# A change to a kernel

A Trainium2 kernel in raw Bass. Each change is traced through the code before it is run; then its result is given, and at the end why.

## The inputs

From the reference program:

~~~python
kernel_name = 'mk_gnn_preln_d4_gnn_r8_d9ea29'
~~~

The reference program's inputs, by name, type and shape:

~~~text
x: float32 [12500, 64]
src: int32 [200000]
dst: int32 [200000]
edge_attr_8: float32 [200000, 8]
L0_gnn_pp_W1: float32 [64, 64]
L0_gnn_pp_b1: float32 [64]
L0_gnn_pp_W2: float32 [64, 64]
L0_gnn_pp_b2: float32 [64]
L0_gnn_pi_W1: float32 [128, 64]
L0_gnn_pi_b1: float32 [64]
L0_gnn_pi_W2: float32 [64, 64]
L0_gnn_pi_b2: float32 [64]
L0_gnn_pi_W3: float32 [64, 512]
L0_gnn_ii_W1: float32 [64, 64]
L0_gnn_ii_b1: float32 [64]
L0_gnn_ii_W2: float32 [64, 64]
L0_gnn_ii_b2: float32 [64]
L1_gnn_W1: float32 [64, 64]
L1_gnn_W2: float32 [64, 64]
L1_gnn_W3: float32 [64, 64]
L3_gnn_eps: float32 []
L3_gnn_W1: float32 [64, 64]
L3_gnn_b1: float32 [64]
L3_gnn_W2: float32 [64, 64]
L3_gnn_b2: float32 [64]
~~~

## The kernel

This version passes the check below. Parts that the changes do not touch are left out, as marked.

~~~python
import numpy as np
import concourse.bass as bass
from concourse import mybir
from contextlib import ExitStack
F32 = mybir.dt.float32
F16 = mybir.dt.float16
F8 = mybir.dt.float8e4
I32 = mybir.dt.int32
U8 = mybir.dt.uint8
ALU = mybir.AluOpType
ACT = mybir.ActivationFunctionType
AX = mybir.AxisListType
P = 128
D = 64
NB = 8
N_NODES = 12500
N_EDGES = 200000
TILES = -(-N_NODES // P)
NP = TILES * P
TAIL = N_NODES - (TILES - 1) * P
GROUPS = 7
GT = TILES // GROUPS
GC = GT * P
BANKS = 4
BC = GC // BANKS
LO = 2048.0
A_BYTES = GROUPS * NP * GC
KC = 2
CHUNKS = TILES // KC
SLOTS = 7
W = P
ET = 8
EG = ET * P
STEPS = 98
EGROUPS = 2 * STEPS
ETILES = EGROUPS * ET
EP = ETILES * P
SPAN = -(-N_EDGES // P)
SHIFTS = 7 * GROUPS
KW = SPAN + 2 * SHIFTS
SC = 16
SCOLS = SC * STEPS
LAYERS = 7
class Chain:
    def __init__(self, eng, sem, start=0):
        self.eng, self.sem, self.start, self.n = eng, sem, start, 0
    def mark(self, ins):
        ins.then_inc(self.sem, 1)
        self.n += 1
    def wait(self):
        self.eng.wait_ge(self.sem, self.start + self.n)
    def __call__(self, ins):
        self.mark(ins)
        self.wait()
def centre_and_scale(nc, ch, x, xc, sq, small, out, var_ready, root_ready, n):
    wide = [P, GT, D]
    s1, mean, s2, rstd = (small[:, i, :] for i in range(4))
    ch(nc.vector.tensor_reduce(out=s1, in_=x, op=ALU.add, axis=AX.X))
    ch(nc.vector.tensor_scalar(mean, s1, -1.0 / D, None, ALU.mult))
    ch(nc.vector.tensor_tensor(xc, x, mean.unsqueeze(2).to_broadcast(wide), ALU.add))
    ch(nc.vector.scalar_tensor_tensor(out=sq, in0=xc, scalar=1.0 / D, in1=xc, op0=ALU.mult, op1=ALU.mult))
    nc.vector.tensor_reduce(out=s2, in_=sq, op=ALU.add, axis=AX.X).then_inc(var_ready, 1)
    ch.eng.wait_ge(root_ready, n)
    ch(nc.vector.reciprocal(rstd, s2))
    return nc.vector.scalar_tensor_tensor(out=out, in0=xc, scalar=0.0,
                                          in1=rstd.unsqueeze(2).to_broadcast(wide), op0=ALU.max, op1=ALU.mult)
def split(nc, ch, v, table, tmp):
    ch(nc.vector.tensor_copy(table[:, :, 0:D], v))
    ch(nc.vector.tensor_tensor(tmp, v, table[:, :, 0:D], ALU.subtract))
    return nc.vector.tensor_scalar(table[:, :, D:2 * D], tmp, LO, None, ALU.mult)
def build(nc, w, out, debug=None):
    x, srcT, dstT, src_row, dst_row, basisT = (w[n] for n in ("x", "srcT", "dstT", "src_row", "dst_row", "basisT"))
    A = nc.dram_tensor("counts", (A_BYTES,), U8, kind="Internal").ap()
    Us = nc.dram_tensor("u_source", (NP, 2 * D), F32, kind="Internal").ap()
    Ud = nc.dram_tensor("u_target", (NP + W, 2 * D), F32, kind="Internal").ap()
    A_cells = A.rearrange("(n a) -> n a", a=1)
    A_blocks = A.rearrange("(g p k c) -> g p k c", g=GROUPS, p=P, k=TILES)
    A_flat = A.rearrange("(p n) -> p n", p=P)
    with ExitStack() as ctx:
        sb = lambda n, s, d: ctx.enter_context(nc.sbuf_tensor(n, s, d))
        sem = lambda n: ctx.enter_context(nc.semaphore(n))
        T = {}
        T["x"] = sb("x_sb", [P, TILES, D], F32)
        T["ident"] = sb("ident", [P, P], F32)
        T["M"] = sb("M_sb", [P, 4, D], F32)
        T["c2"] = sb("c2", [P, 1], F32)
        T["iib1"] = sb("iib1", [P, D], F32)
        T["ones"] = sb("ones", [1, P], F32)
        T["nodeid"] = sb("nodeid", [P, EGROUPS], F32)
        T["eps"] = sb("eps", [P, 1], F32)
        T["deg"] = sb("deg", [P, TILES], F32)
        T["iota_w"] = sb("iota_w", [P, W], F32)
        with ExitStack() as edge:
            esb = lambda n, s, d: edge.enter_context(nc.sbuf_tensor(n, s, d))
            T["srcT"] = esb("srcT_sb", [P, ETILES + ET], I32)
            T["dloc"] = esb("dloc", [P, ETILES], F32)
            T["cell"] = esb("cell", [P, SCOLS + ET], I32)
            T["count"] = esb("count", [P, SCOLS + ET], F8)
            zero = esb("zero", [P, 12544], U8)
            zeroed = sem("zeroed")
            T["zeroed"] = zeroed
            prepare(nc, ctx, T, A_flat, zero, zeroed, x, srcT, dstT, src_row, dst_row, w, Us, Ud)
            T["aggT"] = esb("aggT", [D + 1, NP + W], F32)
            T["zero"] = zero
            edges(nc, ctx, T, A_cells, Us, Ud, w)
            after_edges(nc, T, w)
        dense(nc, T, A_blocks, w, out)
def prepare(nc, ctx, T, A_flat, zero, zeroed, x, srcT, dstT, src_row, dst_row, w, Us, Ud):
    with ExitStack() as c:
        sb = lambda n, s, d: c.enter_context(nc.sbuf_tensor(n, s, d))
        ps = lambda n, s: c.enter_context(nc.psum_tensor(n, s, F32))
        sem = lambda n: c.enter_context(nc.semaphore(n))
# ... lines 113 to 117 left out
        dT = sb("dT", [P, ETILES], I32)
        base_row = sb("base_row", [1, EGROUPS], F32)
        base_bc = sb("base_bc", [P, EGROUPS], F32)
        iota_i = sb("iota_i", [P, W + 1], I32)
        iota_p = sb("iota_p", [P, 1], F32)
# ... lines 123 to 135 left out
        S = {n: sem("p_" + n) for n in (
# ... lines 137 to 140 left out
        def _(sp):
            sp.dma_start(x_sb[:, 0:TILES - 1, :], x[0:(TILES - 1) * P, :].rearrange("(k p) d -> p k d", p=P)).then_inc(S["x"], 16)
            sp.wait_ge(S["zinit"], 2)
            sp.dma_start(x_sb[0:TAIL, TILES - 1, :], x[(TILES - 1) * P:N_NODES, :]).then_inc(S["x"], 16)
            for r, t in ((src_row, sA), (dst_row, dA)):
                lap = bass.AP(tensor=r.tensor, offset=r.offset, ap=[[SPAN, P], [1, KW]])
                sp.dma_start(t[:, :], lap).then_inc(S["keys"], 16)
            sp.dma_start(T["srcT"][:, 0:ETILES], srcT).then_inc(S["srcT"], 16)
            sp.dma_start(dT[:, :], dstT).then_inc(S["dT"], 16)
            with sp.Fori(0, GROUPS) as g:
                sp.wait_ge(S["tb_ev"], 4 * g + 4)
                sp.dma_start(Us.rearrange("(k p) d -> p k d", p=P)[:, bass.ds(g * GT, GT), :], us[:, :, :, :].rearrange("p k h d -> p k (h d)")).then_inc(S["st"], 16)
                sp.dma_start(Ud[0:NP, :].rearrange("(k p) d -> p k d", p=P)[:, bass.ds(g * GT, GT), :], ud[:, :, :, :].rearrange("p k h d -> p k (h d)")).then_inc(S["st"], 16)
            sp.dma_start(Ud[NP:NP + W, :], x_sb[:, 0:2, :].rearrange("p k d -> p (k d)")).then_inc(S["st"], 16)
            sp.wait_ge(S["st"], 16 * (2 * GROUPS + 1))
            sp.wait_ge(S["srcT"], 16)
        @blk.gpsimd
        def _(pool):
            nc.gpsimd.memset(zero[:, :], 0).then_inc(S["zinit"], 1)
            nc.gpsimd.memset(x_sb[:, TILES - 1, :], 0.0).then_inc(S["zinit"], 1)
            nc.gpsimd.memset(ident[:, :], 0.0).then_inc(S["id0"], 1)
            pool.wait_ge(S["id0"], 1)
            pool.affine_select(out=ident[:, :], in_=ident[:, :], compare_op=ALU.not_equal, fill=1.0,
                               base=0, pattern=[[-1, P]], channel_multiplier=1).then_inc(S["ident"], 1)
            nc.gpsimd.iota(iota_i[:, 0:W], pattern=[[1, W]], base=0, channel_multiplier=0).then_inc(S["iotas"], 1)
            nc.gpsimd.iota(iota_i[:, W:W + 1], pattern=[[0, 1]], base=0, channel_multiplier=1).then_inc(S["iotas"], 1)
            pool.wait_ge(S["zinit"], 2)
            pool.wait_ge(S["x"], 32)
            pool.wait_ge(S["keys"], 32)
            pool.wait_ge(S["dT"], 16)
            width = zero.shape[1]
            with pool.Fori(0, A_BYTES // P // width) as i:
                pool.dma_start(A_flat[:, bass.ds(i * width, width)], zero[:, :]).then_inc(zeroed, 16)
        @blk.scalar
        def _(act):
            loads = [(ppW1[:, :], w["pp_W1"]), (ppW2[:, :], w["pp_W2"]), (piW2[:, :], w["pi_W2"]), (iiW1[:, :], w["ii_W1"]),
                     (piW1T[:, :], w["pi_W1T"]), (W3T[:, :, :], w["pi_W3T"]),
                     (ppb1[:, :], w["pp_b1"]), (ppb2[:, :], w["pp_b2"]), (pib1[:, :], w["pi_b1"]),
                     (pib2[0:D, :], w["pi_b2"]), (pib2[D:P, :], w["pi_b2"]), (T["iib1"][:, :], w["ii_b1"].to_broadcast([P, D]))]
            assert len(loads) == n_weights
            for t, a in loads:
                act.dma_start(t, a).then_inc(S["w"], 16)
            act.wait_ge(S["w"], 16 * n_weights)
            act.wait_ge(S["dve"], 1)
            act.wait_ge(S["wts"], 1)
            nc.scalar.copy(Cab[:, :], psA[0:D, 0, 0:2 * D])
            nc.scalar.activation(T["c2"][:, :], psA[:, 1, 0:1], ACT.Identity, bias=pib2[:, :])
            nc.scalar.copy(T["M"][:, :, :], psA[:, 2, 0:4 * D].rearrange("p (c m) -> p c m", c=4)).then_inc(S["wtsdone"], 1)
            cols = [512, 512, 512, GC - 3 * 512]
            act.wait_ge(S["eps"], 1)
            with act.Fori(0, GROUPS) as g:
                act.wait_ge(S["var"], g + 1)
                nc.scalar.activation(small[:, 2, :], small[:, 2, :], ACT.Sqrt, bias=T["eps"][:, :]).then_inc(S["root"], 1)
                for b in range(4):
                    act.wait_ge(S["tp"], 4 * g + b + 1)
                    nc.scalar.copy(hT[:, 512 * b:512 * b + cols[b]], psA[0:D, b, 0:cols[b]]).then_inc(S["tp_ev"], 1)
                for b in range(4):
                    act.wait_ge(S["z1"], 4 * g + b + 1)
                    nc.scalar.activation(t1T[:, BC * b:BC * b + BC], psB[0:D, b, 0:BC], ACT.Tanh, bias=ppb1[:, :]).then_inc(S["z1_ev"], 1)
                for b in range(4):
                    act.wait_ge(S["z2"], 4 * g + b + 1)
                    nc.scalar.activation(p1T[:, BC * b:BC * b + BC], psA[0:D, b, 0:BC], ACT.Identity, bias=ppb2[:, :]).then_inc(S["z2_ev"], 1)
                act.wait_ge(S["st"], 32 * g)
                for b in range(4):
                    act.wait_ge(S["tb"], 4 * g + b + 1)
                    n = cols[b] // P
                    v = psB[:, b, 0:cols[b]].rearrange("p (k h d) -> p k h d", h=2, d=D)
                    twice = [P, n, 2, D]
                    nc.scalar.copy(us[:, 4 * b:4 * b + n, :, :], v[:, :, 0, :].unsqueeze(2).to_broadcast(twice))
                    nc.scalar.copy(ud[:, 4 * b:4 * b + n, :, :], v[:, :, 1, :].unsqueeze(2).to_broadcast(twice)).then_inc(S["tb_ev"], 1)
        @blk.vector
        def _(dve):
            ch = Chain(dve, S["dve"])
            nc.vector.memset(T["ones"][:, :], 1.0)
            nc.vector.memset(T["eps"][:, :], 1e-5).then_inc(S["eps"], 1)
            nc.vector.memset(T["srcT"][:, ETILES:ETILES + ET], 0)
            nc.vector.memset(later[:, :], 0.0)
            nc.vector.memset(earlier[:, :], 0.0)
            nc.vector.memset(T["cell"][:, :], 1 << 29)
            nc.vector.memset(T["count"][:, :].bitcast(U8), 0)
            dve.wait_ge(S["w"], 16 * n_weights)
            ch(nc.vector.tensor_copy(piW2d[:, :, :], piW2[:, :].unsqueeze(1).to_broadcast([D, 2, D])))
            dve.wait_ge(S["keys"], 32)
            ch(nc.vector.tensor_scalar(gidx[:, :], dA[:, :], GC, None, ALU.is_ge))
            for i in range(2, GROUPS):
                ch(nc.vector.scalar_tensor_tensor(out=gidx[:, :], in0=dA[:, :], scalar=float(GC * i), in1=gidx[:, :], op0=ALU.is_ge, op1=ALU.add))
            nc.vector.tensor_scalar(t1[:, :], sA[:, :], 127, None, ALU.bitwise_and)
            ch(nc.vector.tensor_scalar(t2[:, :], sA[:, :], 7, None, ALU.logical_shift_right))
            ch(nc.vector.scalar_tensor_tensor(out=t1[:, :], in0=t1[:, :], scalar=float(TILES), in1=t2[:, :], op0=ALU.mult, op1=ALU.add))
            ch(nc.vector.tensor_scalar(t2[:, :], dA[:, :], 7, None, ALU.logical_shift_right))
            ch(nc.vector.scalar_tensor_tensor(out=t1[:, :], in0=t1[:, :], scalar=float(GT), in1=t2[:, :], op0=ALU.mult, op1=ALU.add))
            ch(nc.vector.scalar_tensor_tensor(out=t1[:, :], in0=gidx[:, :], scalar=float((NP - 1) * GT), in1=t1[:, :], op0=ALU.mult, op1=ALU.add))
            nc.vector.tensor_scalar(t2[:, :], dA[:, :], 127, None, ALU.bitwise_and)
            ch(nc.vector.tensor_scalar(t1[:, :], t1[:, :], 7, None, ALU.logical_shift_left))
            ch(nc.vector.tensor_tensor(key[:, :], t1[:, :], t2[:, :], ALU.bitwise_or))
            dve.wait_ge(S["dT"], 16)
            dve.wait_ge(S["iotas"], 2)
            nc.vector.tensor_copy(base_row[:, :], dT[0:1, :].rearrange("p (g t) -> p g t", t=ET)[:, :, 0]).then_inc(S["base"], 1)
            nc.vector.tensor_copy(T["iota_w"][:, :], iota_i[:, 0:W])
            ch(nc.vector.tensor_copy(iota_p[:, :], iota_i[:, W:W + 1]))
            dve.wait_ge(S["basebc"], 1)
            ch(nc.vector.tensor_copy(base_bc[:, :], psB[:, 0, 0:EGROUPS]))
            nc.vector.tensor_scalar(T["nodeid"][:, :], base_bc[:, :], iota_p[:, :], None, ALU.add)
            ch(nc.vector.tensor_tensor(T["dloc"][:, :].rearrange("p (g t) -> p g t", t=ET), dT[:, :].rearrange("p (g t) -> p g t", t=ET),
                                       base_bc[:, :].unsqueeze(2).to_broadcast([P, EGROUPS, ET]), ALU.subtract))
            dve.wait_ge(S["x"], 32)
            dve.wait_ge(S["zinit"], 2)
            before = ch.n
            step = 5 + 3 * (SHIFTS // GROUPS)
            reach = SPAN + SHIFTS
            diffs = (t1, t2)
            with dve.Fori(0, GROUPS) as g:
                ch = Chain(dve, S["dve"], before + g * step)
                dve.wait_ge(S["tp"], 4 * g)
                centre_and_scale(nc, ch, x_sb[:, bass.ds(g * GT, GT), :], xc[:, :, :], sq[:, :, :], small, hst[:, :, :],
                                 S["var"], S["root"], g + 1).then_inc(S["h_ready"], 1)
                for u in range(SHIFTS // GROUPS):
                    s = g * (SHIFTS // GROUPS) + (u + 1)
                    diff = diffs[u % 2]
                    ch(nc.vector.tensor_tensor(diff[:, 0:reach], key[:, 0:reach], key[:, bass.ds(s, reach)], ALU.bitwise_xor))
                    ch.mark(nc.vector.scalar_tensor_tensor(out=later[:, :], in0=diff[:, SHIFTS:reach], scalar=0.0, in1=later[:, :], op0=ALU.is_equal, op1=ALU.add))
                    ch.mark(nc.vector.scalar_tensor_tensor(out=earlier[:, :], in0=diff[:, bass.ds(SHIFTS - s, SPAN)], scalar=0.0, in1=earlier[:, :], op0=ALU.is_equal, op1=ALU.add))
                ch.wait()
                assert ch.n == step, ch.n
            ch = Chain(dve, S["dve"], before + GROUPS * step)
            nc.vector.tensor_scalar(T["count"][:, 0:SPAN], later[:, :], 1.0, None, ALU.add, saturate=False)
            ch(nc.vector.tensor_scalar(t2[:, 0:SPAN], earlier[:, :], 0.0, float(1 << 29), ALU.is_gt, ALU.mult))
            ch(nc.vector.tensor_tensor(T["cell"][:, 0:SPAN], key[:, SHIFTS:SHIFTS + SPAN], t2[:, 0:SPAN], ALU.bitwise_or))
        @blk.tensor
        def _(pe):
            pe.wait_ge(S["dve"], 1)
            pe.wait_ge(S["w"], 16 * n_weights)
            mm = nc.tensor.matmul
            mm(psA[0:D, 0, 0:D], piW1T[:, 0:D], piW2[:, :], start=True, stop=True)
            mm(psA[0:D, 0, D:2 * D], piW1T[:, D:2 * D], piW2[:, :], start=True, stop=True)
            mm(psA[:, 1, 0:1], piW2d[:, :, :], pib1[:, :], start=True, stop=True)
            for q in range(4):
                last = mm(psA[:, 2, q * D:(q + 1) * D], W3T[:, 2 * q:2 * q + 2, :], iiW1[:, :], start=True, stop=True)
            last.then_inc(S["wts"], 1)
            pe.wait_ge(S["base"], 1)
            mm(psB[:, 0, 0:EGROUPS], T["ones"][:, :], base_row[:, :], start=True, stop=True).then_inc(S["basebc"], 1)
            pe.wait_ge(S["ident"], 1)
            pe.wait_ge(S["wtsdone"], 1)
            with pe.Fori(0, GROUPS) as g:
                pe.wait_ge(S["h_ready"], g + 1)
                pe.wait_ge(S["z2_ev"], 4 * g)
                pe.sem_inc(S["passed"], 1)
                for t in range(GT):
                    last = nc.tensor.transpose(psA[0:D, t // 4, (t % 4) * P:(t % 4 + 1) * P], hst[:, t, :], ident[:, :])
                    if t % 4 == 3 or t == GT - 1:
                        last.then_inc(S["tp"], 1)
                pe.wait_ge(S["tb_ev"], 4 * g)
                for b in range(4):
                    pe.wait_ge(S["tp_ev"], 4 * g + min(b + 1, 4))
                    pe.sem_inc(S["passed"], 1)
                    mm(psB[0:D, b, 0:BC], ppW1[:, :], hT[:, BC * b:BC * b + BC], start=True, stop=True).then_inc(S["z1"], 1)
                for b in range(4):
                    pe.wait_ge(S["z1_ev"], 4 * g + b + 1)
                    pe.sem_inc(S["passed"], 1)
                    mm(psA[0:D, b, 0:BC], ppW2[:, :], t1T[:, BC * b:BC * b + BC], start=True, stop=True).then_inc(S["z2"], 1)
                for t in range(GT):
                    if t % 4 == 0:
                        pe.wait_ge(S["z2_ev"], 4 * g + min(t // 4 + 2, 4))
                        pe.sem_inc(S["passed"], 1)
                    last = mm(psB[:, t // 4, (t % 4) * P:(t % 4 + 1) * P], p1T[:, t * P:(t + 1) * P], Cab[:, :], start=True, stop=True)
                    if t % 4 == 3 or t == GT - 1:
                        last.then_inc(S["tb"], 1)
def edges(nc, ctx, T, A_cells, Us, Ud, w):
    dst_seq, basisT = w["dst_seq"], w["basisT"]
    with ExitStack() as c:
        sb = lambda n, s, d: c.enter_context(nc.sbuf_tensor(n, s, d))
        ps = lambda n, s: c.enter_context(nc.psum_tensor(n, s, F32))
        sem = lambda n: c.enter_context(nc.semaphore(n))
        two = lambda f, n, *a: [f(f"{n}{q}", *a) for q in range(2)]
        basis = two(sb, "basis", [P, 4, EG], F32)
        dst_all = two(sb, "dst_all", [P, EG], I32)
        window = two(sb, "window", [P, 2 * D], F32)
        from_node = two(sb, "from_node", [P, EG], F32)
        to_node = two(sb, "to_node", [P, ET, W], F32)
        gathered = two(sb, "gathered", [P, ET, 2 * D], F32)
        u = two(sb, "u", [P, 512], F32)
        z = two(sb, "z", [P, 4, 512], F32)
        msg = two(sb, "msg", [P, ET, D + 1], F32)
        src_now = two(sb, "src_now", [P, ET], I32)
        cell_now = two(sb, "cell_now", [P, ET], I32)
        count_now = two(sb, "count_now", [P, ET], U8)
        ps_u = two(ps, "ps_u", [P, 512])
        ps_m = two(ps, "ps_m", [P, ET, D])
        ps_w = ps("ps_w", [P, W])
        aggT = T["aggT"]
        S = {n: sem("e_" + n) for n in "init made staged0 staged1 placed0 placed1 loaded0 loaded1 rows0 rows1 cells0 cells1 u0 u1 u_out z_done m_done m_bias0 m_bias1 tanh0 tanh1 summed added passed".split()}
        blk = c.enter_context(nc.Block())
        base_of = lambda eng, g: eng.value_load(dst_seq[bass.ds(g * EG, 1)].unsqueeze(0), min_val=0, max_val=NP - 1)
        @blk.sync
        def _(sp):
            with sp.Fori(0, STEPS) as t:
                for q in range(2):
                    g = 2 * t + q
                    base = base_of(sp, g)
                    sp.wait_ge(S["z_done"], 4 * t + 2 * q)
                    for h in range(2):
                        rows = basisT[h:NB:2, bass.ds(g * EG, EG)]
                        rows = bass.AP(tensor=rows.tensor, offset=rows.offset, ap=[[0, D]] + [list(a) for a in rows.ap])
                        sp.dma_start(basis[q][h * D:(h + 1) * D, :, :], rows).then_inc(S[f"loaded{q}"], 16)
                    sp.dma_start(dst_all[q][:, :], dst_seq[bass.ds(g * EG, EG)].unsqueeze(0).to_broadcast([P, EG])).then_inc(S[f"loaded{q}"], 16)
                    sp.dma_start(window[q][:, :], Ud[bass.ds(base, W), :]).then_inc(S[f"loaded{q}"], 16)
        @blk.gpsimd
        def _(pool):
            pool.wait_ge(T["zeroed"], 16 * (A_BYTES // P // T["zero"].shape[1]))
            with pool.Fori(0, STEPS) as t:
                for q in range(2):
                    pool.wait_ge(S[f"u{q}"], 2 * t)
                    pool.wait_ge(S[f"staged{q}"], t + 1)
                    pool.sem_inc(S["passed"], 1)
                    for i in range(ET):
                        pool.indirect_dma_start(gathered[q][:, i, :], None, Us, bass.IndirectOffsetOnAxis(ap=src_now[q][:, i:i + 1], axis=0)).then_inc(S[f"rows{q}"], 16)
                    for i in range(ET):
                        pool.indirect_dma_start(A_cells, bass.IndirectOffsetOnAxis(ap=cell_now[q][:, i:i + 1], axis=0), count_now[q][:, i:i + 1], None,
                                                bounds_check=A_BYTES - 1, oob_is_err=False).then_inc(S[f"cells{q}"], 16)
            for q in range(2):
                pool.wait_ge(S[f"cells{q}"], 16 * ET * STEPS)
        @blk.scalar
        def _(act):
            act.wait_ge(S["init"], 1)
            act.sem_inc(S["u_out"], 2)
            with act.Fori(0, STEPS) as t:
                for q in range(2):
                    for h in range(2):
                        n = 4 * t + 2 * q + h
                        act.wait_ge(S[f"u{q}"], 2 * t + h + 1)
                        act.wait_ge(S["z_done"], n + 1)
                        nc.scalar.activation(u[h][:, :], ps_u[h][:, :], ACT.Identity, bias=T["c2"][:, :]).then_inc(S["u_out"], 1)
                    act.wait_ge(S[f"m_bias{q}"], t + 1)
                    nc.scalar.activation(msg[q][:, :, 0:D], msg[q][:, :, 0:D], ACT.Tanh).then_inc(S[f"tanh{q}"], 1)
        @blk.vector
        def _(dve):
            nc.vector.memset(aggT[:, :], 0.0)
            for q in range(2):
                nc.vector.memset(msg[q][:, :, :], 1.0)
            def stage(t, q):
                dve.wait_ge(S[f"rows{q}"], 16 * ET * t)
                dve.wait_ge(S[f"cells{q}"], 16 * ET * t)
                at = bass.ds((2 * t + q) * ET, ET)
                nc.vector.tensor_copy(src_now[q][:, :], T["srcT"][:, at])
                nc.vector.tensor_copy(cell_now[q][:, :], T["cell"][:, at])
                nc.vector.tensor_copy(count_now[q][:, :], T["count"][:, at].bitcast(U8)).then_inc(S[f"staged{q}"], 1)
            stage(0, 0)
            nc.vector.memset(u[0][:, 0:1], 0.0).then_inc(S["z_done"], 2)
            dve.sem_inc(S["init"], 1)
            with dve.Fori(0, STEPS) as t:
                for q in range(2):
                    g = 2 * t + q
                    if q == 0:
                        stage(t, 1)
                    base = base_of(dve, g)
                    dve.wait_ge(S[f"loaded{q}"], 64 * t + 64)
                    dve.wait_ge(S[f"u{q}"], 2 * t)
                    nc.vector.tensor_scalar(from_node[q][:, :], dst_all[q][:, :], T["nodeid"][:, bass.ds(g, 1)], None, ALU.is_equal).then_inc(S[f"placed{q}"], 1)
                    dve.wait_ge(S["summed"], g)
                    places = T["dloc"][:, bass.ds(g * ET, ET)].unsqueeze(2).to_broadcast([P, ET, W])
                    nc.vector.tensor_tensor(to_node[q][:, :, :], T["iota_w"][:, :].unsqueeze(1).to_broadcast([P, ET, W]), places, ALU.is_equal).then_inc(S[f"placed{q}"], 1)
                    for h in range(2):
                        n = 4 * t + 2 * q + h
                        dve.wait_ge(S["u_out"], n + 3)
                        dve.wait_ge(S["m_done"], n + 1)
                        nc.vector.tensor_tensor(z[h][:, :, :], u[h][:, :].unsqueeze(1).to_broadcast([P, 4, 512]), basis[q][:, :, 512 * h:512 * h + 512], ALU.mult).then_inc(S["z_done"], 1)
                    dve.wait_ge(S["m_done"], 4 * t + 2 * q + 4)
                    nc.vector.tensor_tensor(msg[q][:, :, 0:D], ps_m[q][:, :, :], T["iib1"][:, :].unsqueeze(1).to_broadcast([P, ET, D]), ALU.add).then_inc(S[f"m_bias{q}"], 1)
                    if q == 0:
                        stage(t + 1, 0)
                    dve.wait_ge(S["summed"], g + 1)
                    dve.wait_ge(S["added"], g)
                    there = aggT[:, bass.ds(base, W)]
                    nc.vector.tensor_tensor(there, there, ps_w[0:D + 1, :], ALU.add).then_inc(S["added"], 1)
        @blk.tensor
        def _(pe):
            mm = nc.tensor.matmul
            pe.wait_ge(S["init"], 1)
            pe.sem_inc(S["m_done"], 2)
            with pe.Fori(0, STEPS) as t:
                for q in range(2):
                    g = 2 * t + q
                    pe.wait_ge(S[f"loaded{q}"], 64 * t + 64)
                    pe.wait_ge(S[f"placed{q}"], 2 * t + 1)
                    pe.wait_ge(S[f"rows{q}"], 16 * ET * (t + 1))
                    for h in range(2):
                        n = 4 * t + 2 * q + h
                        pe.wait_ge(S["u_out"], n + 1)
                        pe.sem_inc(S["passed"], 1)
                        mm(ps_u[h][:, :], window[q][:, :], from_node[q][:, 512 * h:512 * h + 512], start=True, stop=False)
                        for i in range(4):
                            last = mm(ps_u[h][:, i * P:(i + 1) * P], gathered[q][:, 4 * h + i, :], T["ident"][:, :], start=False, stop=(i == 3))
                        last.then_inc(S[f"u{q}"], 1)
                    pe.wait_ge(S[f"m_bias{q}"], t)
                    for h in range(2):
                        pe.wait_ge(S["z_done"], 4 * t + 2 * q + h + 3)
                        pe.sem_inc(S["passed"], 1)
                        for i in range(4):
                            for k in range(4):
                                last = mm(ps_m[q][:, 4 * h + i, :], z[h][:, k, i * P:(i + 1) * P], T["M"][:, k, :], start=(k == 0), stop=(k == 3))
                        last.then_inc(S["m_done"], 1)
                    pe.wait_ge(S[f"tanh{q}"], t + 1)
                    pe.wait_ge(S["added"], g)
                    pe.sem_inc(S["passed"], 1)
                    for i in range(ET):
                        last = mm(ps_w[0:D + 1, :], msg[q][:, i, :], to_node[q][:, i, :], start=(i == 0), stop=(i == ET - 1))
                    last.then_inc(S["summed"], 1)
def after_edges(nc, T, w):
    with ExitStack() as c:
        sb = lambda n, s, d: c.enter_context(nc.sbuf_tensor(n, s, d))
        sem = lambda n: c.enter_context(nc.semaphore(n))
        sums = sb("sums", [D + 1, GC], F32)
        W2e = sb("W2e", [D + 1, D + 1], F32)
        ps_x = c.enter_context(nc.psum_tensor("ps_x", [P, 2, 512], F32))
        half = GT // 2
        x_sb, deg = T["x"], T["deg"]
        S = {n: sem("f_" + n) for n in "w0 w staged used ready read passed".split()}
        blk = c.enter_context(nc.Block())
        @blk.sync
        def _(sp):
            sp.wait_ge(S["w0"], 2)
            sp.dma_start(W2e[0:D, 0:D], w["ii_W2"]).then_inc(S["w"], 16)
            sp.dma_start(W2e[D:D + 1, 0:D], w["ii_b2"]).then_inc(S["w"], 16)
        @blk.gpsimd
        def _(pool):
            with pool.Fori(0, GROUPS) as g:
                pool.wait_ge(S["used"], 2 * g)
                nc.gpsimd.tensor_copy(sums[:, :], T["aggT"][:, bass.ds(g * GC, GC)]).then_inc(S["staged"], 1)
        @blk.vector
        def _(dve):
            nc.vector.memset(W2e[:, :], 0.0).then_inc(S["w0"], 1)
            dve.wait_ge(S["w0"], 1)
            nc.vector.memset(W2e[D:D + 1, D:D + 1], 1.0).then_inc(S["w0"], 1)
            with dve.Fori(0, GROUPS) as g:
                for b in range(2):
                    dve.wait_ge(S["used"], 2 * g + b + 1)
                    got = ps_x[:, b, 0:half * (D + 1)].rearrange("p (k d) -> p k d", k=half)
                    at = bass.ds(g * GT + b * half, half)
                    nc.vector.tensor_tensor(x_sb[:, at, :], x_sb[:, at, :], got[:, :, 0:D], ALU.add)
                    nc.vector.tensor_copy(deg[:, at], got[:, :, D]).then_inc(S["read"], 1)
        @blk.tensor
        def _(pe):
            pe.wait_ge(S["w"], 32)
            with pe.Fori(0, GROUPS) as g:
                pe.wait_ge(S["staged"], g + 1)
                for b in range(2):
                    pe.wait_ge(S["read"], 2 * g)
                    for i in range(half):
                        at = (b * half + i) * P
                        last = nc.tensor.matmul(ps_x[:, b, i * (D + 1):(i + 1) * (D + 1)], sums[:, at:at + P], W2e[:, :], start=True, stop=True)
                    last.then_inc(S["used"], 1)
GCN, LIGHT, GIN = "gcn", "light", "gin"
KINDS = [GCN, GCN, GCN, LIGHT, LIGHT, LIGHT, GIN]
TRANSPOSING = [n for n, k in enumerate(KINDS) if k != LIGHT]
NORMS = [2, 5]
def dense(nc, T, A_blocks, w, out):
    with ExitStack() as c:
        sb = lambda n, s, d: c.enter_context(nc.sbuf_tensor(n, s, d))
        sem = lambda n: c.enter_context(nc.semaphore(n))
# ... lines 500 to 510 left out
        WHL = [sb(f"WHL{i}", [P, D], F32) for i in range(3)]
        WT = [sb(f"WT{i}", [P, D], F32) for i in range(3)]
# ... lines 513 to 515 left out
        ps_a = c.enter_context(nc.psum_tensor("ps_a", [P, BANKS, 512], F32))
        ps_t = c.enter_context(nc.psum_tensor("ps_t", [P, 4, 512], F32))
        S = {n: sem("d_" + n) for n in "w w0 wready deg1 deg2 dve var root input a_free staged tp tp_out sums agg_out post read hidden hidden_out passed".split()}
# ... lines 519 to 524 left out
        def _(sp):
            sp.wait_ge(S["w0"], 1)
            for i, n in enumerate(("gcn_W1T", "gcn_W2T", "gcn_W3T")):
                for t, p0 in ((WHL[i], 0), (WHL[i], D), (WT[i], 0)):
                    sp.dma_start(t[p0:p0 + D, :], w[n]).then_inc(S["w"], 16)
            for t, p0 in ((G1HL, 0), (G1HL, D), (G1T, 0)):
                sp.dma_start(t[p0:p0 + D, :], w["gin_W1T"]).then_inc(S["w"], 16)
            sp.dma_start(g1b[:, :], w["gin_b1"]).then_inc(S["w"], 16)
            sp.dma_start(eps1[:, :], w["gin_eps"].to_broadcast([P, 1])).then_inc(S["w"], 16)
            sp.dma_start(G2[0:D, :], w["gin_W2T"]).then_inc(S["w"], 16)
            sp.dma_start(G2[D:D + 1, :], w["gin_b2"]).then_inc(S["w"], 16)
            for n in range(LAYERS):
                with sp.Fori(0, GROUPS) as g:
                    for k in range(CHUNKS):
                        sp.wait_ge(S["a_free"], (GROUPS * n + g) * CHUNKS + (k + 1))
                        sp.sem_inc(S["passed"], 1)
                        block = A_blocks[bass.ds(g, 1), :, KC * k:KC * k + KC, :].rearrange("g p k c -> p (g k) c")
                        sp.dma_start(ring[k % SLOTS][:, :, :], block).then_inc(a_in[k % SLOTS], 16)
            sp.wait_ge(S["input"], GROUPS * (LAYERS + 1))
            sp.dma_start(out[0:(TILES - 1) * P, :].rearrange("(k p) d -> p k d", p=P), x_sb[:, 0:TILES - 1, :]).then_inc(S["w"], 16)
            sp.dma_start(out[(TILES - 1) * P:N_NODES, :], x_sb[0:TAIL, TILES - 1, :]).then_inc(S["w"], 16)
            sp.wait_ge(S["w"], 16 * 18)
        @blk.gpsimd
        def _(pool):
            for j, n in enumerate(TRANSPOSING):
                pool.wait_ge(S["input"], GROUPS * (n + 1))
                with pool.Fori(0, GROUPS) as g:
                    pool.wait_ge(S["tp"], 4 * (GROUPS * j + g))
                    nc.gpsimd.tensor_copy(hst[:, :, :], h[:, bass.ds(g * GT, GT), :]).then_inc(S["staged"], 1)
        @blk.scalar
        def _(act):
            act.wait_ge(S["deg1"], 2)
            nc.scalar.activation(inv1[:, :], inv1[:, :], ACT.Sqrt).then_inc(S["deg2"], 1)
            nc.scalar.activation(inv2[:, :], inv2[:, :], ACT.Sqrt).then_inc(S["deg2"], 1)
            def root(n):
                act.wait_ge(S["var"], n)
                nc.scalar.activation(small[:, 2, :], small[:, 2, :], ACT.Sqrt, bias=T["eps"][:, :]).then_inc(S["root"], 1)
            with act.Fori(0, GROUPS) as g:
                root(g + 1)
            for n, kind in enumerate(KINDS):
                with act.Fori(0, GROUPS) as g:
                    if n in TRANSPOSING:
                        j = GROUPS * TRANSPOSING.index(n) + g
                        for b in range(4):
                            act.wait_ge(S["tp"], 4 * j + (b + 1))
                            nc.scalar.copy(hT[0:D, 512 * b:512 * b + cols[b]], ps_t[0:D, b, 0:cols[b]]).then_inc(S["tp_out"], 1)
                    for b in range(BANKS):
                        act.wait_ge(S["sums"], 4 * (GROUPS * n + g) + (b + 1))
                        nc.scalar.copy(agg[:, BC * b:BC * b + BC], ps_a[:, b, 0:BC]).then_inc(S["agg_out"], 1)
                    if kind == GIN:
                        for b in range(BANKS):
                            act.wait_ge(S["hidden"], 4 * g + b + 1)
                            nc.scalar.activation(rT[0:D, BC * b:BC * b + BC], ps_t[0:D, b, 0:BC], ACT.Relu, bias=g1b[:, :]).then_inc(S["hidden_out"], 1)
                    if n in NORMS:
                        root(GROUPS * (1 + NORMS.index(n)) + g + 1)
        @blk.vector
        def _(dve):
# ... lines 582 to 586 left out
            nc.vector.tensor_copy(IHL[0:D, :], ident[0:D, 0:D])
            nc.vector.tensor_scalar(IHL[D:P, :], ident[D:P, D:P], 1.0 / LO, None, ALU.mult).then_inc(S["w0"], 1)
            nc.vector.tensor_scalar(inv1[:, :], deg[:, :], 1.0, None, ALU.add).then_inc(S["deg1"], 1)
            nc.vector.tensor_scalar(inv2[:, :], deg[:, :], 1.0, None, ALU.max).then_inc(S["deg1"], 1)
            ch(nc.vector.tensor_scalar(t98[:, :], deg[:, :], 0.0, None, ALU.is_gt))
            dve.wait_ge(S["deg2"], 2)
# ... lines 593 to 598 left out
            ch(nc.vector.tensor_scalar(eps1[:, :], eps1[:, :], 1.0, None, ALU.add))
            nc.vector.tensor_scalar(G1T[0:D, :], G1T[0:D, :], eps1[0:D, :], None, ALU.mult).then_inc(S["wready"], 1)
            def scaled(ch, v, inv, g):
                ch(nc.vector.tensor_tensor(tmp[:, :, :], v, inv[:, bass.ds(g * GT, GT)].unsqueeze(2).to_broadcast(wide), ALU.mult))
                return tmp[:, :, :]
            def norm(ch, at, to, n):
                dve.sem_inc(S["passed"], 1)
                ch(centre_and_scale(nc, ch, x_sb[:, at, :], xc[:, :, :], sq[:, :, :], small, to, S["var"], S["root"], n))
# ... lines 607 to 616 left out
            STEPS_OF = {"first": 9, "gcn": 4, "gcn_last": 11, "light": 4, "light_last": 9, "gin": 0}
            def first(ch, g, at):
                norm(ch, at, h[:, at, :], g + 1)
                split(nc, ch, scaled(ch, h[:, at, :], inv1, g), table[0][:, at, :], sq[:, :, :]).then_inc(S["input"], 1)
            start = loop(ch.n, first)
            for n, kind in enumerate(KINDS):
                to = table[(n + 1) % 2]
                def got(g, b):
                    dve.wait_ge(S["post"], 2 * (GROUPS * n + g) + (b + 1))
                    return ps_t[:, b, 0:half * D].rearrange("p (k d) -> p k d", k=half)
                def factor(inv, g, b):
                    return inv[:, bass.ds(g * GT + b * half, half)].unsqueeze(2).to_broadcast([P, half, D])
                def gcn(ch, g, at):
# ... lines 630 to 633 left out
                    ch(nc.vector.tensor_copy(h[:, at, :], hb[:, :, :]))
                    split(nc, ch, scaled(ch, hb[:, :, :], inv1, g), to[:, at, :], sq[:, :, :]).then_inc(S["input"], 1)
                def gcn_last(ch, g, at):
                    for b in range(2):
# ... lines 638 to 642 left out
                    ch(nc.vector.scalar_tensor_tensor(out=x_sb[:, at, :], in0=hb[:, :, :], scalar=0.25, in1=x_sb[:, at, :], op0=ALU.mult, op1=ALU.add))
                    split(nc, ch, scaled(ch, hb[:, :, :], inv2, g), to[:, at, :], sq[:, :, :]).then_inc(S["input"], 1)
                def light_sum(ch, g, at):
                    for b in range(2):
# ... lines 647 to 650 left out
                def light(ch, g, at):
                    light_sum(ch, g, at)
                    split(nc, ch, scaled(ch, hb[:, :, :], inv2, g), to[:, at, :], sq[:, :, :]).then_inc(S["input"], 1)
                def light_last(ch, g, at):
                    light_sum(ch, g, at)
                    norm(ch, at, h[:, at, :], 2 * GROUPS + g + 1)
                    split(nc, ch, h[:, at, :], to[:, at, :], sq[:, :, :]).then_inc(S["input"], 1)
                def gin(ch, g, at):
                    for b in range(2):
# ... lines 660 to 668 left out
        def _(pe):
# ... lines 670 to 672 left out
            for n, kind in enumerate(KINDS):
                pe.wait_ge(S["input"], GROUPS * (n + 1))
                with pe.Fori(0, GROUPS) as g:
                    G = GROUPS * n + g
                    if n in TRANSPOSING:
                        pe.wait_ge(S["staged"], GROUPS * TRANSPOSING.index(n) + g + 1)
                        pe.wait_ge(S["read"] if kind != GIN else S["input"], G if kind != GIN else GROUPS * (n + 1) + g)
                        pe.sem_inc(S["passed"], 1)
                        for t in range(GT):
# ... lines 682 to 689 left out
                        pe.sem_inc(S["passed"], 1)
# ... lines 691 to 704 left out
                    if kind == GIN:
                        for b in range(BANKS):
                            at = slice(BC * b, BC * b + BC)
                            mm(ps_t[0:D, b, 0:BC], G1HL[:, :], agg[:, at], start=True, stop=False)
                            mm(ps_t[0:D, b, 0:BC], G1T[:, :], hT[:, at], start=False, stop=True).then_inc(S["hidden"], 1)
                        pe.wait_ge(S["hidden_out"], 4 * g + 4)
                        pe.sem_inc(S["passed"], 1)
                    for t in range(GT):
# ... lines 713 to 721 left out
                        if t % half == half - 1:
                            last.then_inc(S["post"], 1)
def padded_edges(src, dst):
    after = P * SPAN + SHIFTS - N_EDGES
    i = np.arange(after, dtype=np.int32)
    lead = np.full(SHIFTS, NP - 1, np.int32)
    return (np.concatenate([lead, src, NP - 1 - i % 3]).astype(np.int32),
            np.concatenate([lead, dst, N_NODES + i // 3]).astype(np.int32))
def lay_out(x, src, dst, edge_attr_8, **w):
    flat = np.ascontiguousarray
    pad = EP - N_EDGES
    src_row, dst_row = padded_edges(src, dst)
    tiles = lambda a, v: flat(np.concatenate([a, np.full(pad, v, np.int32)]).reshape(ETILES, P).T)
    return {
        "x": x, "src_row": src_row, "dst_row": dst_row,
        "srcT": tiles(src, 0), "dstT": tiles(dst, NP - 1),
        "dst_seq": np.concatenate([dst, np.full(pad, NP - 1, np.int32)]),
        "basisT": flat(np.concatenate([edge_attr_8, np.zeros((pad, NB), np.float32)]).T),
        "pp_W1": w["L0_gnn_pp_W1"], "pp_b1": w["L0_gnn_pp_b1"].reshape(D, 1),
        "pp_W2": w["L0_gnn_pp_W2"], "pp_b2": w["L0_gnn_pp_b2"].reshape(D, 1),
        "pi_W1T": flat(w["L0_gnn_pi_W1"].reshape(2, D, D).transpose(2, 0, 1)).reshape(D, 2 * D),
        "pi_b1": w["L0_gnn_pi_b1"].reshape(D, 1), "pi_W2": w["L0_gnn_pi_W2"], "pi_b2": w["L0_gnn_pi_b2"].reshape(D, 1),
        "pi_W3T": flat(w["L0_gnn_pi_W3"].reshape(D, D, NB).transpose(1, 2, 0)),
        "ii_W1": w["L0_gnn_ii_W1"], "ii_b1": w["L0_gnn_ii_b1"].reshape(1, D),
        "ii_W2": w["L0_gnn_ii_W2"], "ii_b2": w["L0_gnn_ii_b2"].reshape(1, D),
        "gcn_W1T": flat(w["L1_gnn_W1"].T), "gcn_W2T": flat(w["L1_gnn_W2"].T), "gcn_W3T": flat(w["L1_gnn_W3"].T),
        "gin_eps": w["L3_gnn_eps"].reshape(1, 1), "gin_W1T": flat(w["L3_gnn_W1"].T), "gin_b1": w["L3_gnn_b1"].reshape(D, 1),
        "gin_W2T": flat(w["L3_gnn_W2"].T), "gin_b2": w["L3_gnn_b2"].reshape(1, D),
    }
def kernel(**inputs):
    import concourse.bacc as bacc
    from concourse.bass_utils import run_bass_kernel_spmd
    nc = bacc.Bacc("TRN2", target_bir_lowering=False, num_devices=1)
    arrays = lay_out(**{k: np.asarray(v) for k, v in inputs.items()})
    aps = {k: nc.dram_tensor("in_" + k, a.shape, mybir.dt.from_np(a.dtype), kind="ExternalInput").ap() for k, a in arrays.items()}
    out = nc.dram_tensor("out", (N_NODES, D), F32, kind="ExternalOutput").ap()
# ... lines 758 to 761 left out
~~~

## The check

Each version is built for the chip and then run in the instruction-level simulator with its race detector on. The run must end, and the outputs must be finite and agree with the reference within bounds. A version can fail by a data race, a semaphore race, a deadlock, NaN or inf, wrong values, a read of memory that it has not written, or a refusal by the build. The simulator fills memory that was never written with NaN and refuses most reads of bytes that still belong to an earlier tile.

## Change 1, to the kernel above

~~~diff
--- before.py
+++ after.py
@@ -86,14 +86,14 @@
         T["c2"] = sb("c2", [P, 1], F32)
         T["iib1"] = sb("iib1", [P, D], F32)
         T["ones"] = sb("ones", [1, P], F32)
-        T["nodeid"] = sb("nodeid", [P, EGROUPS], F32)
+        T["nodeid"] = sb("nodeid", [P, EGROUPS + 1], F32)
         T["eps"] = sb("eps", [P, 1], F32)
         T["deg"] = sb("deg", [P, TILES], F32)
         T["iota_w"] = sb("iota_w", [P, W], F32)
         with ExitStack() as edge:
             esb = lambda n, s, d: edge.enter_context(nc.sbuf_tensor(n, s, d))
             T["srcT"] = esb("srcT_sb", [P, ETILES + ET], I32)
-            T["dloc"] = esb("dloc", [P, ETILES], F32)
+            T["dloc"] = esb("dloc", [P, ETILES + ET], F32)
             T["cell"] = esb("cell", [P, SCOLS + ET], I32)
             T["count"] = esb("count", [P, SCOLS + ET], F8)
             zero = esb("zero", [P, 12544], U8)
@@ -169,8 +169,14 @@
             pool.wait_ge(S["keys"], 32)
             pool.wait_ge(S["dT"], 16)
             width = zero.shape[1]
-            with pool.Fori(0, A_BYTES // P // width) as i:
+            def fill(i):
                 pool.dma_start(A_flat[:, bass.ds(i * width, width)], zero[:, :]).then_inc(zeroed, 16)
+            fill(0)
+            fill(1)
+            with pool.Fori(0, A_BYTES // P // width - 2) as i:
+                pool.wait_ge(zeroed, 16 * i + 16)
+                pool.sem_inc(S["passed"], 1)
+                fill(i + 2)
         @blk.scalar
         def _(act):
             loads = [(ppW1[:, :], w["pp_W1"]), (ppW2[:, :], w["pp_W2"]), (piW2[:, :], w["pi_W2"]), (iiW1[:, :], w["ii_W1"]),
@@ -213,6 +219,8 @@
             ch = Chain(dve, S["dve"])
             nc.vector.memset(T["ones"][:, :], 1.0)
             nc.vector.memset(T["eps"][:, :], 1e-5).then_inc(S["eps"], 1)
+            nc.vector.memset(T["nodeid"][:, EGROUPS:EGROUPS + 1], -1.0)
+            nc.vector.memset(T["dloc"][:, ETILES:ETILES + ET], -1.0)
             nc.vector.memset(T["srcT"][:, ETILES:ETILES + ET], 0)
             nc.vector.memset(later[:, :], 0.0)
             nc.vector.memset(earlier[:, :], 0.0)
@@ -240,8 +248,8 @@
             ch(nc.vector.tensor_copy(iota_p[:, :], iota_i[:, W:W + 1]))
             dve.wait_ge(S["basebc"], 1)
             ch(nc.vector.tensor_copy(base_bc[:, :], psB[:, 0, 0:EGROUPS]))
-            nc.vector.tensor_scalar(T["nodeid"][:, :], base_bc[:, :], iota_p[:, :], None, ALU.add)
-            ch(nc.vector.tensor_tensor(T["dloc"][:, :].rearrange("p (g t) -> p g t", t=ET), dT[:, :].rearrange("p (g t) -> p g t", t=ET),
+            nc.vector.tensor_scalar(T["nodeid"][:, 0:EGROUPS], base_bc[:, :], iota_p[:, :], None, ALU.add)
+            ch(nc.vector.tensor_tensor(T["dloc"][:, 0:ETILES].rearrange("p (g t) -> p g t", t=ET), dT[:, :].rearrange("p (g t) -> p g t", t=ET),
                                        base_bc[:, :].unsqueeze(2).to_broadcast([P, EGROUPS, ET]), ALU.subtract))
             dve.wait_ge(S["x"], 32)
             dve.wait_ge(S["zinit"], 2)
@@ -328,22 +336,26 @@
         ps_m = two(ps, "ps_m", [P, ET, D])
         ps_w = ps("ps_w", [P, W])
         aggT = T["aggT"]
-        S = {n: sem("e_" + n) for n in "init made staged0 staged1 placed0 placed1 loaded0 loaded1 rows0 rows1 cells0 cells1 u0 u1 u_out z_done m_done m_bias0 m_bias1 tanh0 tanh1 summed added passed".split()}
+        S = {n: sem("e_" + n) for n in "init staged0 staged1 from0 from1 to0 to1 loaded0 loaded1 rows0 rows1 cells0 cells1 u0 u1 u_out z_done m_done m_bias0 m_bias1 tanh0 tanh1 summed added passed".split()}
         blk = c.enter_context(nc.Block())
-        base_of = lambda eng, g: eng.value_load(dst_seq[bass.ds(g * EG, 1)].unsqueeze(0), min_val=0, max_val=NP - 1)
+        base_of = lambda eng, g: eng.value_load(dst_seq[bass.ds((g + 1) * EG, 1)].unsqueeze(0), min_val=0, max_val=NP - 1)
         @blk.sync
         def _(sp):
+            def load(t, q):
+                g = 2 * t + q
+                base = base_of(sp, g)
+                sp.wait_ge(S["z_done"], 4 * t + 2 * q)
+                for h in range(2):
+                    rows = basisT[h:NB:2, bass.ds(g * EG, EG)]
+                    rows = bass.AP(tensor=rows.tensor, offset=rows.offset, ap=[[0, D]] + [list(a) for a in rows.ap])
+                    sp.dma_start(basis[q][h * D:(h + 1) * D, :, :], rows).then_inc(S[f"loaded{q}"], 16)
+                sp.dma_start(dst_all[q][:, :], dst_seq[bass.ds((g + 1) * EG, EG)].unsqueeze(0).to_broadcast([P, EG])).then_inc(S[f"loaded{q}"], 16)
+                sp.dma_start(window[q][:, :], Ud[bass.ds(base, W), :]).then_inc(S[f"loaded{q}"], 16)
             with sp.Fori(0, STEPS) as t:
                 for q in range(2):
-                    g = 2 * t + q
-                    base = base_of(sp, g)
-                    sp.wait_ge(S["z_done"], 4 * t + 2 * q)
-                    for h in range(2):
-                        rows = basisT[h:NB:2, bass.ds(g * EG, EG)]
-                        rows = bass.AP(tensor=rows.tensor, offset=rows.offset, ap=[[0, D]] + [list(a) for a in rows.ap])
-                        sp.dma_start(basis[q][h * D:(h + 1) * D, :, :], rows).then_inc(S[f"loaded{q}"], 16)
-                    sp.dma_start(dst_all[q][:, :], dst_seq[bass.ds(g * EG, EG)].unsqueeze(0).to_broadcast([P, EG])).then_inc(S[f"loaded{q}"], 16)
-                    sp.dma_start(window[q][:, :], Ud[bass.ds(base, W), :]).then_inc(S[f"loaded{q}"], 16)
+                    load(t, q)
+            load(STEPS, 0)
+            sp.wait_ge(S["loaded0"], 64 * (STEPS + 1))
         @blk.gpsimd
         def _(pool):
             pool.wait_ge(T["zeroed"], 16 * (A_BYTES // P // T["zero"].shape[1]))
@@ -384,44 +396,66 @@
                 nc.vector.tensor_copy(src_now[q][:, :], T["srcT"][:, at])
                 nc.vector.tensor_copy(cell_now[q][:, :], T["cell"][:, at])
                 nc.vector.tensor_copy(count_now[q][:, :], T["count"][:, at].bitcast(U8)).then_inc(S[f"staged{q}"], 1)
+            def place_from(t, q):
+                dve.wait_ge(S[f"loaded{q}"], 64 * t + 64)
+                dve.wait_ge(S[f"u{q}"], 2 * t)
+                nc.vector.tensor_scalar(from_node[q][:, :], dst_all[q][:, :], T["nodeid"][:, bass.ds(2 * t + q, 1)], None, ALU.is_equal).then_inc(S[f"from{q}"], 1)
+            def place_to(t, q):
+                g = 2 * t + q
+                places = T["dloc"][:, bass.ds(g * ET, ET)].unsqueeze(2).to_broadcast([P, ET, W])
+                nc.vector.tensor_tensor(to_node[q][:, :, :], T["iota_w"][:, :].unsqueeze(1).to_broadcast([P, ET, W]), places, ALU.is_equal).then_inc(S[f"to{q}"], 1)
+            def add(g):
+                base = base_of(dve, g - 1)
+                dve.wait_ge(S["added"], g)
+                there = aggT[:, bass.ds(base, W)]
+                nc.vector.tensor_tensor(there, there, ps_w[0:D + 1, :], ALU.add).then_inc(S["added"], 1)
+            nc.vector.memset(to_node[1][:, :, :], 0.0)
             stage(0, 0)
-            nc.vector.memset(u[0][:, 0:1], 0.0).then_inc(S["z_done"], 2)
+            dve.wait_ge(S["staged0"], 1)
             dve.sem_inc(S["init"], 1)
+            dve.sem_inc(S["z_done"], 2)
+            place_from(0, 0)
+            place_to(0, 0)
             with dve.Fori(0, STEPS) as t:
                 for q in range(2):
                     g = 2 * t + q
+                    following = (t, 1) if q == 0 else (t + 1, 0)
                     if q == 0:
                         stage(t, 1)
-                    base = base_of(dve, g)
-                    dve.wait_ge(S[f"loaded{q}"], 64 * t + 64)
-                    dve.wait_ge(S[f"u{q}"], 2 * t)
-                    nc.vector.tensor_scalar(from_node[q][:, :], dst_all[q][:, :], T["nodeid"][:, bass.ds(g, 1)], None, ALU.is_equal).then_inc(S[f"placed{q}"], 1)
-                    dve.wait_ge(S["summed"], g)
-                    places = T["dloc"][:, bass.ds(g * ET, ET)].unsqueeze(2).to_broadcast([P, ET, W])
-                    nc.vector.tensor_tensor(to_node[q][:, :, :], T["iota_w"][:, :].unsqueeze(1).to_broadcast([P, ET, W]), places, ALU.is_equal).then_inc(S[f"placed{q}"], 1)
                     for h in range(2):
                         n = 4 * t + 2 * q + h
+                        dve.wait_ge(S[f"loaded{q}"], 64 * t + 64)
                         dve.wait_ge(S["u_out"], n + 3)
                         dve.wait_ge(S["m_done"], n + 1)
                         nc.vector.tensor_tensor(z[h][:, :, :], u[h][:, :].unsqueeze(1).to_broadcast([P, 4, 512]), basis[q][:, :, 512 * h:512 * h + 512], ALU.mult).then_inc(S["z_done"], 1)
+                    place_from(*following)
                     dve.wait_ge(S["m_done"], 4 * t + 2 * q + 4)
                     nc.vector.tensor_tensor(msg[q][:, :, 0:D], ps_m[q][:, :, :], T["iib1"][:, :].unsqueeze(1).to_broadcast([P, ET, D]), ALU.add).then_inc(S[f"m_bias{q}"], 1)
+                    dve.wait_ge(S["summed"], g + 1)
+                    place_to(*following)
+                    add(g)
                     if q == 0:
                         stage(t + 1, 0)
-                    dve.wait_ge(S["summed"], g + 1)
-                    dve.wait_ge(S["added"], g)
-                    there = aggT[:, bass.ds(base, W)]
-                    nc.vector.tensor_tensor(there, there, ps_w[0:D + 1, :], ALU.add).then_inc(S["added"], 1)
+            dve.wait_ge(S["summed"], EGROUPS + 1)
+            add(EGROUPS)
         @blk.tensor
         def _(pe):
             mm = nc.tensor.matmul
             pe.wait_ge(S["init"], 1)
             pe.sem_inc(S["m_done"], 2)
+            def sum_group(q, n, before):
+                pe.wait_ge(S[f"tanh{q}"], n)
+                pe.wait_ge(S[f"to{q}"], n)
+                pe.wait_ge(S["added"], before)
+                pe.sem_inc(S["passed"], 1)
+                for i in range(ET):
+                    last = mm(ps_w[0:D + 1, :], msg[q][:, i, :], to_node[q][:, i, :], start=(i == 0), stop=(i == ET - 1))
+                last.then_inc(S["summed"], 1)
             with pe.Fori(0, STEPS) as t:
                 for q in range(2):
                     g = 2 * t + q
                     pe.wait_ge(S[f"loaded{q}"], 64 * t + 64)
-                    pe.wait_ge(S[f"placed{q}"], 2 * t + 1)
+                    pe.wait_ge(S[f"from{q}"], t + 1)
                     pe.wait_ge(S[f"rows{q}"], 16 * ET * (t + 1))
                     for h in range(2):
                         n = 4 * t + 2 * q + h
@@ -439,12 +473,8 @@
                             for k in range(4):
                                 last = mm(ps_m[q][:, 4 * h + i, :], z[h][:, k, i * P:(i + 1) * P], T["M"][:, k, :], start=(k == 0), stop=(k == 3))
                         last.then_inc(S["m_done"], 1)
-                    pe.wait_ge(S[f"tanh{q}"], t + 1)
-                    pe.wait_ge(S["added"], g)
-                    pe.sem_inc(S["passed"], 1)
-                    for i in range(ET):
-                        last = mm(ps_w[0:D + 1, :], msg[q][:, i, :], to_node[q][:, i, :], start=(i == 0), stop=(i == ET - 1))
-                    last.then_inc(S["summed"], 1)
+                    sum_group(1 - q, t + q, g)
+            sum_group(1, STEPS, EGROUPS)
 def after_edges(nc, T, w):
     with ExitStack() as c:
         sb = lambda n, s, d: c.enter_context(nc.sbuf_tensor(n, s, d))
@@ -735,8 +765,8 @@
     return {
         "x": x, "src_row": src_row, "dst_row": dst_row,
         "srcT": tiles(src, 0), "dstT": tiles(dst, NP - 1),
-        "dst_seq": np.concatenate([dst, np.full(pad, NP - 1, np.int32)]),
-        "basisT": flat(np.concatenate([edge_attr_8, np.zeros((pad, NB), np.float32)]).T),
+        "dst_seq": np.concatenate([np.zeros(EG, np.int32), dst, np.full(pad + EG, NP - 1, np.int32)]),
+        "basisT": flat(np.concatenate([edge_attr_8, np.zeros((pad + EG, NB), np.float32)]).T),
         "pp_W1": w["L0_gnn_pp_W1"], "pp_b1": w["L0_gnn_pp_b1"].reshape(D, 1),
         "pp_W2": w["L0_gnn_pp_W2"], "pp_b2": w["L0_gnn_pp_b2"].reshape(D, 1),
         "pi_W1T": flat(w["L0_gnn_pi_W1"].reshape(2, D, D).transpose(2, 0, 1)).reshape(D, 2 * D),
~~~

### Trace

1. The hunks, in the diff's order.
- `nodeid` grows to 197 columns and `dloc` to 1576 columns.
- The zero fill becomes `fill(0)`, `fill(1)`, then a loop of `A_BYTES // P // width - 2` trips with a wait on `zeroed`.
- DVE memsets write the new tails of `nodeid` and `dloc`; their main writes are sliced.
- Edge semaphores: `made`, `placed0` and `placed1` go; `from0`, `from1`, `to0` and `to1` come.
- `base_of` and the `dst_all` load move one group later in `dst_seq`. SP loads one extra group.
- DVE places group g+1 during trip g and adds group g-1. `to_node[1]` gets a memset, and the memset of `u[0]` goes.
- PE sums group g-1 in trip g, with one sum after the loop.
- `dst_seq` gains a leading and a trailing group; `basisT` gains a trailing one.

2. Space. Growth is 4 + 32 bytes per partition. In `edges` the persistent tensors take 29092 bytes, the edge-scope tensors 33032, `aggT` 50688 and the local tensors 91344, in all 204156. That is about 8,700 below about 212,800. The prepare total cannot be formed exactly from the printed lines, and the growth is small. Semaphores in `edges` go from 24 to 25.

3. Do the new tails have writers? The last following group is `(STEPS, 0)`, so `nodeid` column 196 and `dloc` columns 1568 to 1575 are read. The two memsets of -1.0 write exactly those. The sliced `tensor_scalar` and `tensor_tensor` cover 0:196 and 0:1568, matching `base_bc` and `dT`. Closed.

4. DRAM bounds. `dst_seq` holds 1024 + 200000 + 704 + 1024 = 202752 = 198·1024 elements. SP at g=196 reads from 197·1024 for 1024, exactly to the end. `basisT` has 197·1024 columns and g=196 reads the last 1024. Its base is 12543, so the `Ud` rows end at 12671, inside 12672. DVE's `add(g)` reads index g·1024, so g=0 gives 0 and g=196 gives the first edge of group 195. Closed.

5. First PE sum: `sum_group(1, 0, 0)` waits for zeros. Who wrote its operands? DVE memsets `msg[1]` and `to_node[1]`, then `stage(0, 0)` increments `staged0`. DVE waits on it before `dve.sem_inc(S["init"], 1)`, and PE waits on `init`. Therefore `ps_w` becomes 0, and `add(0)` adds 0 at columns 0 to 127. Closed by `dve.wait_ge(S["staged0"], 1)`.

6. Counts for the sums. At t=0, q=1, group 0 needs tanh0 >= 1 and to0 >= 1. The preamble `place_to(0, 0)` gives to0=1. At t=50, q=0, group 99 needs tanh1 >= 50 and to1 >= 50, which are the increments for t=0 to 49. After the loop, tanh1 and to1 reach 98 and `added` reaches 196. The last sum brings `summed` to 197, which DVE waits for. The counts agree.

7. Can `to_node` be overwritten while read? In trip g DVE writes the slot of group g+1, which group g-1 used. `dve.wait_ge(S["summed"], g + 1)` stands before it, and that sum read group g-1. `msg[q]` at trip g was last read by the sum in trip g-1, waited for by DVE in that trip. `ps_w` is rewritten only after `added` >= g. All three close.

8. `from_node` and the loads. `place_from(t, 1)` waits u1 >= 2t, and `place_from(t + 1, 0)` waits u0 >= 2t+2: both name group g-1's last reader. Load g waits z_done >= 2g, which is group g-2's second product counted after the initial 2. Thus `basis`, `dst_all` and `window` are free. The four increments of one load are complete before the next load of that parity can be issued, so the `loaded` waits have one meaning. The extra load waits for 392 of 394.

9. Does the removed memset of `u[0]` leave a gap? Its count of 2 now comes from `sem_inc`. ACT writes all of `u[h]` before DVE reads it under u_out >= n+3, so nothing needs the memset.

10. Deadlock? In trip g DVE does z, place_from, bias, then waits for the sum. PE does u, m, then the sum of group g-1, whose tanh came from trip g-1. `place_from` needs load g+1, which needs z of group g-1, already done. For the next trip, PE's `from` count comes before the bias. Trip 97, q=1 is fed by `load(STEPS, 0)`. No cycle.

11. The fill. A_BYTES/128/12544 = 7·12544·1792/(128·12544) = 98 transfers, so the loop runs 96 trips and `i + 2` reaches 97. The final wait 16·98 still covers all of them, and the destinations are disjoint with a constant source, so the data are right.

12. What meets the wait inside that loop? `fill(0)` and `fill(1)` are both issued with `.then_inc(zeroed, 16)` and nothing between them. Then `pool.wait_ge(zeroed, 16 * i + 16)` at i=0 asks for 16 of a possible 32. The Trainium skill (DMA: Bandwidth & Descriptors) says that a transfer's engines finish independently, that completion is not ordered between DMAs of one queue, and that with two in flight on one semaphore the later one's early increments can fill the count. So 16 can be met by fill 0, by fill 1, or by a mixture.

13. Does a later trip settle it? At i=50 transfers 0 to 51 are issued, the possible total is 832, and the wait asks for 816. Transfer 51 may supply increments that transfer 50 has not. At i=95, 97 are issued (1552) and 1536 is asked. Every trip is ambiguous. The old code waited only once, for the full 1568. Other printed DMA waits take the full issued count, and the ring in `dense` uses one semaphore per slot, `a_in[k % SLOTS]`.

14. Is `passed` a concern, now raised by Pool and PE in prepare? No printed line waits on it. It orders nothing among the fills either.

15. Weighing. The pipelined edge loop closes on values, counts, bounds and order. The one fault is the wait on `zeroed` with two transfers outstanding. It harms no byte, but it is a wait that different increments can meet, present from the first trip on every schedule. A detector that treats one queue's transfers as completing in order would let it through; otherwise the forecast is a semaphore race in the fill loop.

Verdict before the run: it fails with a semaphore race (chance of passing: 36 in 100).

### Result

The version failed with a semaphore race.

~~~text
SemaphoreRace: Pool (I-109) waits for semaphore $100 zeroed >= 16, which can be met by Pool (I-97) (incremented it to 16) and also by Pool (I-98) (incremented it to 32): on hardware the wait may pass after either.
~~~

## Trying a fix

Step 12 found this fault. The message's I-97 and I-98 correspond to `fill(0)` and `fill(1)`, and I-109 to the loop's first wait, 16 on `zeroed`. Each outstanding fill needs its own semaphore, so that every wait asks for all increments issued on it.

~~~diff
--- before.py
+++ after.py
@@ -98,5 +98,5 @@
             T["count"] = esb("count", [P, SCOLS + ET], F8)
             zero = esb("zero", [P, 12544], U8)
-            zeroed = sem("zeroed")
+            zeroed = [sem(f"zeroed{q}") for q in range(2)]
             T["zeroed"] = zeroed
             prepare(nc, ctx, T, A_flat, zero, zeroed, x, srcT, dstT, src_row, dst_row, w, Us, Ud)
@@ -170,12 +170,13 @@
             pool.wait_ge(S["dT"], 16)
             width = zero.shape[1]
-            def fill(i):
-                pool.dma_start(A_flat[:, bass.ds(i * width, width)], zero[:, :]).then_inc(zeroed, 16)
-            fill(0)
-            fill(1)
-            with pool.Fori(0, A_BYTES // P // width - 2) as i:
-                pool.wait_ge(zeroed, 16 * i + 16)
-                pool.sem_inc(S["passed"], 1)
-                fill(i + 2)
+            def fill(i, q):
+                pool.dma_start(A_flat[:, bass.ds(i * width, width)], zero[:, :]).then_inc(zeroed[q], 16)
+            fill(0, 0)
+            fill(1, 1)
+            with pool.Fori(0, A_BYTES // P // width // 2 - 1) as i:
+                for q in range(2):
+                    pool.wait_ge(zeroed[q], 16 * i + 16)
+                    pool.sem_inc(S["passed"], 1)
+                    fill(2 * i + (q + 2), q)
         @blk.scalar
         def _(act):
@@ -359,5 +360,6 @@
         @blk.gpsimd
         def _(pool):
-            pool.wait_ge(T["zeroed"], 16 * (A_BYTES // P // T["zero"].shape[1]))
+            for q in range(2):
+                pool.wait_ge(T["zeroed"][q], 16 * (A_BYTES // P // T["zero"].shape[1] // 2))
             with pool.Fori(0, STEPS) as t:
                 for q in range(2):
~~~

Each parity has one fill outstanding, and its wait asks for all 16·i + 16 increments issued on that semaphore, so nothing uncounted can meet it. The loop's 48 trips of two fills reach transfer 97, and both final waits ask for 784. One more semaphore is used. The main risks are a left-out line that uses `zeroed` and a second fault in the reordered edge loop, which the first error may have hidden; its printed counts agree. Chance of passing: 83 in 100.

The patched version passed the check.

The run confirms the two-semaphore split for the check; the patched version was not run on a chip. The patch cures the fault for the check and keeps the two leading fills, the bounded loop and the new edge pipeline. It costs one more semaphore and requires each parity's own fill to complete before that parity's next one. The printed code shows no other place to mend.

## Why change 1 failed

The DMA skill page gives the ground: the engines finish independently, so an increment that a wait does not count must be ordered after that wait or after the counted increments. The later fill's increment is ordered after neither. Before the change nothing in the loop waited, and the single wait in `edges` took the whole total of 1568. By the code `zero` is constant, the destinations are disjoint, and all fills still finish before any scatter.

On a chip. Only the checker objects to this; by the code and the pages no harm to the result on a chip follows (not run).

The trace in hindsight. The forecast was right. Steps 12 and 13 decided it, and their totals recount: 16 of 32, 816 of 832 and 1536 of 1552. Step 15's doubt, that a checker might treat one queue's transfers as completing in order, is settled by the message. The patched version keeps the new edge pipeline and passed, so the check found no fault in what steps 3 to 10 closed; the prepare total that step 2 left unformed fitted as well.

To carry over. When DMAs share one semaphore, look at each wait for the increments that it does not count: one that is ordered neither after the wait nor after the increments that the wait counts is a semaphore race, even if the data are safe, and one semaphore per outstanding transfer removes it.
